# Head order of the softmax-denominator and reciprocal scratch rows, with the broadcast loads that read them

A Trainium2 kernel in raw Bass, reviewed for correctness before it was run.

## The reference

~~~python
import numpy as np
import jax
import jax.numpy as jnp
def _softmax(x, axis=-1):
    return jax.nn.softmax(x, axis=axis)
def _gelu(x):
    return jax.nn.gelu(x, approximate=True)
def _silu(x):
    return jax.nn.silu(x)
def _sigmoid(x):
    return jax.nn.sigmoid(x)
def _layernorm(x, axis=-1, eps=1e-05):
    m = jnp.mean(x, axis=axis, keepdims=True)
    v = jnp.var(x, axis=axis, keepdims=True)
    return (x - m) / jnp.sqrt(v + eps)
def _scatter_add(tgt, idx, src, axis=0):
    return tgt.at[idx].add(src)
def _segment_sum(src, seg, n):
    return jax.ops.segment_sum(src, seg, n)
kernel_name = 'mk_xattn_seq_d1_seqx_r4_954da3'
def setup_inputs(seed: int=0):
    np.random.seed(seed)
    _w = jnp.asarray
    def _rec_inputs():
        import jax
        import jax.numpy as jnp
        _rk = jax.random.key(seed)
        x = -0.0003929 + 0.9999 * jax.random.normal(jax.random.fold_in(_rk, 1), (16, 112, 1024), jnp.float32)
        _lenS = 112 - jax.random.randint(jax.random.fold_in(_rk, 7), (16,), 0, max(1, 112 // 4) + 1, jnp.int32)
        _lenS2 = 375 - jax.random.randint(jax.random.fold_in(_rk, 8), (16,), 0, max(1, 375 // 4) + 1, jnp.int32)
        _ctx_4096P = jax.random.normal(jax.random.fold_in(_rk, 11), (16, 16, 1024), jnp.float32)
        _ctx_4096c = jax.random.dirichlet(jax.random.fold_in(_rk, 511), 0.3 * jnp.ones((16,), jnp.float32), (16, 375))
        _ctx_4096t = jnp.einsum('bsk,bkd->bsd', _ctx_4096c, _ctx_4096P)
        _ctx_4096t = _ctx_4096t * jax.lax.rsqrt(jnp.mean(jnp.square(_ctx_4096t)) + 1e-12) * 0.953939
        ctx_4096 = 2.81802e-05 + 1.00001 * (_ctx_4096t + 0.3 * jax.random.normal(jax.random.fold_in(_rk, 611), (16, 375, 1024), jnp.float32))
        return (x, ctx_4096)
    x, ctx_4096 = _rec_inputs()
    def _L0_xattn_setup():
        import jax, jax.numpy as jnp
        import numpy as np
        H = 1024
        NH = 32
        NKV = 8
        HD = H // NH
        R = 16
        SCALING = 32.0 / 16.0
        def _lora_linear(x, W, A, B):
            return x @ W + SCALING * (x @ A @ B)
        key = jax.random.key(seed)
        ks = jax.random.split(key, 16)
        d = {'hidden_states': jax.random.normal(ks[0], (4, 256, H), jnp.float32), 'traces': jax.random.normal(ks[1], (4, 256, H), jnp.float32), 'Wq': jax.random.normal(ks[2], (H, H), jnp.float32) * 0.02, 'Aq': jax.random.normal(ks[3], (H, R), jnp.float32) * 0.02, 'Bq': jax.random.normal(ks[4], (R, H), jnp.float32) * 0.02, 'Wk': jax.random.normal(ks[5], (H, NKV * HD), jnp.float32) * 0.02, 'Ak': jax.random.normal(ks[6], (H, R), jnp.float32) * 0.02, 'Bk': jax.random.normal(ks[7], (R, NKV * HD), jnp.float32) * 0.02, 'Wv': jax.random.normal(ks[8], (H, NKV * HD), jnp.float32) * 0.02, 'Av': jax.random.normal(ks[9], (H, R), jnp.float32) * 0.02, 'Bv': jax.random.normal(ks[10], (R, NKV * HD), jnp.float32) * 0.02, 'Wo': jax.random.normal(ks[11], (H, H), jnp.float32) * 0.02, 'Ao': jax.random.normal(ks[12], (H, R), jnp.float32) * 0.02, 'Bo': jax.random.normal(ks[13], (R, H), jnp.float32) * 0.02}
        return d
    _L0_xattn_all = _L0_xattn_setup()
    _L0_xattn_in = {k: v for k, v in _L0_xattn_all.items() if k in ('Wq', 'Aq', 'Bq', 'Wk', 'Ak', 'Bk', 'Wv', 'Av', 'Bv', 'Wo', 'Ao', 'Bo')}
    del _L0_xattn_all
    return {'x': x, 'ctx_4096': ctx_4096, 'L0_xattn_Wq': _L0_xattn_in['Wq'], 'L0_xattn_Aq': _L0_xattn_in['Aq'], 'L0_xattn_Bq': _L0_xattn_in['Bq'], 'L0_xattn_Wk': _L0_xattn_in['Wk'], 'L0_xattn_Ak': _L0_xattn_in['Ak'], 'L0_xattn_Bk': _L0_xattn_in['Bk'], 'L0_xattn_Wv': _L0_xattn_in['Wv'], 'L0_xattn_Av': _L0_xattn_in['Av'], 'L0_xattn_Bv': _L0_xattn_in['Bv'], 'L0_xattn_Wo': _L0_xattn_in['Wo'], 'L0_xattn_Ao': _L0_xattn_in['Ao'], 'L0_xattn_Bo': _L0_xattn_in['Bo']}
def reference(x, ctx_4096, L0_xattn_Wq, L0_xattn_Aq, L0_xattn_Bq, L0_xattn_Wk, L0_xattn_Ak, L0_xattn_Bk, L0_xattn_Wv, L0_xattn_Av, L0_xattn_Bv, L0_xattn_Wo, L0_xattn_Ao, L0_xattn_Bo):
    import jax
    import jax.numpy as jnp
    def _L0_xattn_ref(hidden_states, traces, Wq, Aq, Bq, Wk, Ak, Bk, Wv, Av, Bv, Wo, Ao, Bo):
        import jax, jax.numpy as jnp
        import numpy as np
        H = 1024
        NH = 32
        NKV = 8
        HD = H // NH
        R = 16
        SCALING = 32.0 / 16.0
        def _lora_linear(x, W, A, B):
            return x @ W + SCALING * (x @ A @ B)
        bsz, q_len, _ = hidden_states.shape
        t_len = traces.shape[1]
        groups = NH // NKV
        q = _lora_linear(hidden_states, Wq, Aq, Bq).reshape(bsz, q_len, NH, HD)
        q = jnp.transpose(q, (0, 2, 1, 3))
        k = _lora_linear(traces, Wk, Ak, Bk).reshape(bsz, t_len, NKV, HD)
        v = _lora_linear(traces, Wv, Av, Bv).reshape(bsz, t_len, NKV, HD)
        k = jnp.transpose(k, (0, 2, 1, 3))
        v = jnp.transpose(v, (0, 2, 1, 3))
        k = jnp.repeat(k, groups, axis=1)
        v = jnp.repeat(v, groups, axis=1)
        scores = jnp.einsum('bhqd,bhtd->bhqt', q, k) / jnp.sqrt(jnp.asarray(HD, q.dtype))
        attn = jax.nn.softmax(scores, axis=-1)
        context = jnp.einsum('bhqt,bhtd->bhqd', attn, v)
        context = jnp.transpose(context, (0, 2, 1, 3)).reshape(bsz, q_len, H)
        out = _lora_linear(context, Wo, Ao, Bo)
        return hidden_states + out
    x = _L0_xattn_ref(x, ctx_4096, L0_xattn_Wq, L0_xattn_Aq, L0_xattn_Bq, L0_xattn_Wk, L0_xattn_Ak, L0_xattn_Bk, L0_xattn_Wv, L0_xattn_Av, L0_xattn_Bv, L0_xattn_Wo, L0_xattn_Ao, L0_xattn_Bo)
    return x
_drawn_inputs = setup_inputs
def setup_inputs(seed=0):
    import zlib
    import numpy as np
    out = dict(_drawn_inputs(seed))
    spreads = {}
    factors = {'L0_xattn_Aq': 8.0, 'L0_xattn_Bq': 8.0, 'L0_xattn_Ak': 8.0, 'L0_xattn_Bk': 8.0}
    for name, (base, spread) in spreads.items():
        noise = np.random.default_rng([zlib.crc32(name.encode()), seed]).standard_normal(out[name].shape)
        drawn = base * np.exp(spread * noise) if base else spread * noise
        out[name] = jnp.asarray(drawn.astype(out[name].dtype))
    for name, factor in factors.items():
        out[name] = (out[name] * factor).astype(out[name].dtype)
    return out
~~~

## The kernel before

This version passed the check below.

Parts that the change does not touch are left out, as marked.

~~~python
from contextlib import ExitStack
import concourse.bass as bass
from concourse import mybir
ALU = mybir.AluOpType
ACT = mybir.ActivationFunctionType
AX = mybir.AxisListType
F32 = mybir.dt.float32
F32R = mybir.dt.float32r
B, NQ, H = 16, 112, 1024
NT = 375
NH, NKV, HD = 32, 8, 32
R = 16
LORA = 32.0 / 16.0
P = 128
KC = H // P
HALVES = 2
JH = NKV // HALVES
RH = NH // NKV
QH = RH * NQ
KVW = NKV * HD
TC = 3
TR = NT // TC
NTE = NT + 1
QG = 4
GROUPS = B // QG
SM = 1.0 / float(HD) ** 0.5
ROWS = B * NQ
OT = ROWS // P
BANK = 512
WBLK = H
assert TR * TC == NT and QH <= BANK and OT * P == ROWS and GROUPS * QG == B
STK = 3 * HD
NS = TC * JH
NN = JH * RH
STM = STK + 1
NAT = 0
STB = 2
TURN = 3
VA, VB = 4, 5
CTX = 6
DEN = 7
S_IN_DEN = (3, 5, 7, 9, 11)
FOLD = 2
FOLD_O = 4
DENSE = 4
OUT = (4, 6)
PLAN = sorted(
# ... lines 48 to 53 left out
COST = {"S": QH, "P": 4 * QH, "D": 4 * QH, "N": NTE, "M": 2 * NQ, "V": 3 * KVW, "T": 2 * NT, "K": 3 * NTE,
        "W": 2 * BANK, "O": 6 * BANK}
LAG = 2
OLAG = 4
# ... lines 58 to 86 left out
def score_bank(i):
    return DEN if i in S_IN_DEN else STB
def at_least(eng, sem, n):
    if not isinstance(n, int) or n > 0:
        eng.wait_ge(sem, n)
def xattn_kernel(nc, x, ctxt, Wq, Aq, Bq, Wk, Ak, Bk, Wv, Av, Bv, Wo, Ao, Bo, out):
    stack = ExitStack()
    with stack:
# ... lines 95 to 112 left out
        r_cin = region(TC * H * 4)
        r_ks = region(2 * NKV * NTE * 4)
        r_v = region(2 * TC * KVW * 4)
        r_x = region(QG * H * 4 + 2 * QG * QH * 4)
        at = r_small
        ident, at = place("ident", [P, P], F32, at)
        ones, at = place("ones", [TR, HD], F32, at)
        maxima, at = place("maxima", [NQ, HALVES, JH * RH], F32, at)
        neg_max, at = place("neg_max", [JH * RH, HALVES, NQ], F32R, at)
        a_in, at = place("a_in", [P, KC, R], F32, at)
        a_dup, at = place("a_dup", [P, KC, 4, 32], F32, r_ab)
# ... lines 124 to 128 left out
        for par in range(2):
            qst[par], at = place(f"q_stack{par}", [P, NKV, QH], F32R, at)
        probs, at = place("probs", [TR, TC, JH, QH], F32, at)
        prob_sum, at = place("prob_sum", [TR, JH, QH], F32, at)
# ... lines 133 to 135 left out
        attn = [None, None]
        for h in range(HALVES):
            attn[h], at = place(f"attn{h}", [P, RH, NQ], F32, at)
        assert at <= r_kv
# ... lines 140 to 153 left out
        for par in range(2):
            kst[par], at = place(f"k_stack{par}", [P, NKV, NTE], F32R, at)
        at = r_v
        for par in range(2):
# ... lines 158 to 173 left out
        assert at <= top[0]
        at_raw, at_hi, at_lo, inv, res = ([None, None] for _ in range(5))
        at_raw[0], at = place("attn_rows0", [P, KC, P], F32, r_ab)
        inv[0], at = place("inv_tile0", [P, KC, P], F32, at)
        assert at <= r_w
        at_hi[0], at = place("attn_hi0", [P, KC, P], F32R, max(r_cin, r_ct + KC * H * 4))
# ... lines 180 to 183 left out
        at_lo[1], at = place("attn_lo1", [P, KC, P], F32R, at)
        assert at <= r_w + NKV * QH * 4
        inv[1], at = place("inv_tile1", [P, KC, P], F32, r_ks)
        res[1], at = place("residual1", [P, H], F32, at)
        res[0], at = place("residual0", [P, H], F32, r_ks + NKV * NTE * 4)
        ps = stack.enter_context(nc.psum_tensor("ps", [P, 8, BANK], F32))
        q_scr = nc.dram_tensor("q_scratch", [2, B, HALVES, P, QH], F32, kind="Internal").ap()
        at_scr = nc.dram_tensor("attn_scratch", [P, KC, ROWS], F32, kind="Internal").ap()
        den_scr = nc.dram_tensor("den_scratch", [NH, ROWS], F32, kind="Internal").ap()
        inv_scr = nc.dram_tensor("inv_scratch", [NH, ROWS], F32, kind="Internal").ap()
        def sem(name):
            return stack.enter_context(nc.semaphore(name))
# ... lines 196 to 206 left out
        b_lo = sem("b_lo")
        folded = sem("folded")
        w_summed = sem("w_summed")
        w_hi = sem("w_hi")
        w_lo = [sem("w_lo_dve"), sem("w_lo_pool")]
        x_loaded = [sem("x_loaded0"), sem("x_loaded1")]
        xt_turned = sem("xt_turned")
        xt_hi_set = sem("xt_hi_set")
        xt_lo_set = sem("xt_lo_set")
        q_done = sem("q_done")
        q_hi_set = sem("q_hi_set")
        q_lo_set = sem("q_lo_set")
        q_stored = sem("q_stored")
        ctx_loaded = sem("ctx_loaded")
        ct_turned = sem("ct_turned")
        ct_hi_set = sem("ct_hi_set")
        ct_lo_set = sem("ct_lo_set")
        k_done = sem("k_done")
        k_hi_set = sem("k_hi_set")
        k_lo_set = sem("k_lo_set")
        v_done = sem("v_done")
        v_set = sem("v_set")
        q_in = [[sem(f"q_in{h}{par}") for par in range(2)] for h in range(HALVES)]
        nat_done = sem("nat_done")
        max_done = sem("max_done")
        m_turned = sem("m_turned")
        m_neg = sem("m_neg")
        m_in = [sem("m_in0"), sem("m_in1")]
        st_done = sem("st_done")
        exp_done = sem("exp_done")
        pv_done = sem("pv_done")
        psum_added = sem("prob_sums")
        den_done = sem("den_done")
        den_copied = sem("den_copied")
        den_stored = sem("den_stored")
        den_in = sem("den_in")
        inv_set = sem("inv_set")
        inv_stored = sem("inv_stored")
        attn_set = sem("attn_set")
        attn_stored = [sem("attn_stored0"), sem("attn_stored1")]
        at_in = [sem("at_in0"), sem("at_in1")]
        res_in = [sem("res_in0"), sem("res_in1")]
        inv_in = [sem("inv_in0"), sem("inv_in1")]
        at_normal = sem("at_normal")
        at_hi_set = sem("at_hi_set")
        at_lo_set = sem("at_lo_set")
        o_done = sem("o_done")
        o_added = sem("o_added")
        out_stored = [sem("out_stored0"), sem("out_stored1")]
        block = stack.enter_context(nc.Block())
        x_rows = x.rearrange("b q n -> (b q) n")
        out_rows = out.rearrange("b q n -> (b q) n")
        def ct_bank(b, k):
            return NAT + k % 2 if isinstance(b, int) and b == 0 else TURN
        def q_bank(g, c):
            first = isinstance(g, int) and g == 0 and c in (2, 3)
            return CTX + c % 2 if first else DENSE + c % 2
        def natural(w):
            return w.rearrange("(k p) n -> k p n", p=P)
        W_ALL = [
            (Wq, Aq, Bq, H), (Wk, Ak, Bk, KVW), (Wv, Av, Bv, KVW), (Wo, Ao, Bo, H),
        ]
        W_O = 3
        FIRST_BLOCK = [0, KC, KC + 2, KC + 4, 2 * KC + 4]
        QKV_BLOCKS = FIRST_BLOCK[W_O]
        AB_LOADS = [16 * 5, 16 * 10, 16 * 15, 16 * (15 + NKV + 4)]
        RAW_LOADS = []
        for g in range(FIRST_BLOCK[4]):
            before = RAW_LOADS[g - 2] if g >= 2 else 0
            RAW_LOADS.append(before + 16 * (JH if g >= QKV_BLOCKS else 1))
        def lo_by_pool(g):
            return int(g % 2 == 1 and not KC <= g < QKV_BLOCKS)
        def lo_count(g):
            return sum(lo_by_pool(n) == lo_by_pool(g) for n in range(g + 1))
        def wait_lo(eng, g):
            eng.wait_ge(w_lo[lo_by_pool(g)], lo_count(g))
        def wait_qkv(eng):
            wait_lo(eng, QKV_BLOCKS - 1)
            wait_lo(eng, KC - 1)
        def w_block(w, n):
            if w == 0:
                return wq_hi[:, n, :], wq_lo[:, n, :]
            if w == W_O:
                return wo_hi[:, n, :], wo_lo[:, n, :]
            hi, lo = (wk_hi, wk_lo) if w == 1 else (wv_hi, wv_lo)
            return (t[:, 4 * n:4 * n + 4, :].rearrange("p k n -> p (k n)") for t in (hi, lo))
        def run_steps(eng, step, wo_factors):
            full = ({"A", "D", "V", "T", "N", "Q", "E1"}, {"A", "D", "G", "T", "K", "C", "N", "Q"})
            step(-1, 0, (set(), {"K"}))
            step(-1, 1, ({"V", "T", "N", "E1"}, {"T", "K", "C", "N"}))
            wo_factors()
            step(0, 0, (full[0] - {"D"}, full[1] - {"G"}))
            with eng.Fori(0, (B - 4) // 2) as pair:
                step(pair, 1, full)
                step(pair, 2, full)
            step(B // 2 - 2, 1, (full[0], full[1] - {"C"}))
            step(B // 2 - 1, 0, ({"A", "D", "V", "N", "E1"}, {"A", "D", "G", "N", "W0"}))
            step(B // 2 - 1, 1, ({"A", "D", "W1"}, {"A", "D", "G", "W2"}))
        def store_den(eng, n, b, h):
            eng.wait_ge(den_copied, n + 1)
            eng.dma_start(den_scr[h * NN:(h + 1) * NN, bass.ds(b * NQ, NQ)].rearrange("(j r) q -> j r q", j=JH),
                          den_sb[0:P:HD, :].rearrange("j (r q) -> j r q", r=RH)).then_inc(den_stored, 16)
        def load_den(eng, b):
            eng.dma_start(den_rows[:, :], den_scr[:, bass.ds(b * NQ, NQ)]).then_inc(den_in, 16)
        def store_inv(eng, b):
            eng.wait_ge(inv_set, b + 1)
            eng.dma_start(inv_scr[:, bass.ds(b * NQ, NQ)], inv_rows[:, :]).then_inc(inv_stored, 16)
        @block.sync
        def _(sp):
            def load_ab(w):
                W, A, Bm, width = W_ALL[w]
                if w:
                    sp.wait_ge(a_placed, w)
                    sp.wait_ge(b_lo, w)
                if w == W_O:
                    heads = A.rearrange("(g r d) e -> g d r e", g=NKV, r=RH)
                    for g in range(NKV):
                        half, j = g // JH, g % JH
                        sp.dma_start(a_in[j * HD:(j + 1) * HD, half * RH:(half + 1) * RH, :], heads[g]
                                     ).then_inc(ab_in, 16)
                else:
                    sp.dma_start(a_in[:, :, :], A.rearrange("(k p) r -> p k r", p=P)).then_inc(ab_in, 16)
                for quad in range(4):
                    sp.dma_start(b_in[32 * quad:32 * quad + R, 0:width], Bm).then_inc(ab_in, 16)
            def load_raw(w, n):
                W = W_ALL[w][0]
                g = FIRST_BLOCK[w] + n
                raw = raw2 if w == W_O else raw1
                if g >= 2:
                    sp.wait_ge(w_summed, g - 1)
                if w == W_O:
                    half, r = n // RH, n % RH
                    for j in range(JH):
                        row = ((half * JH + j) * RH + r) * HD
                        sp.dma_start(raw[g % 2][j * HD:(j + 1) * HD, :], W[row:row + HD, :]).then_inc(raw_in[g % 2], 16)
                elif w == 0:
                    sp.dma_start(raw[g % 2][:, :], W[n * P:(n + 1) * P, :]).then_inc(raw_in[g % 2], 16)
                else:
                    sp.dma_start(raw[g % 2][:, :].rearrange("p (k n) -> p k n", k=4),
                                 W[n * 4 * P:(n + 1) * 4 * P, :].rearrange("(k p) n -> p k n", p=P)
                                 ).then_inc(raw_in[g % 2], 16)
            def load_x(g):
                for half in range(2):
                    load_x_half(g, half)
            def load_x_half(g, half):
                cols = slice(half * H // 2, (half + 1) * H // 2)
                sp.dma_start(x_in[:, :, cols], x[bass.ds(g * QG, QG), :, cols].rearrange("b q n -> q b n")
                             ).then_inc(x_loaded[half], 16)
            def load_ctx(b):
                sp.dma_start(ctx_in[:, :, :],
                             ctxt[bass.ds(b, 1), :, :].rearrange("b (t p) n -> p (b t) n", p=TR)
                             ).then_inc(ctx_loaded, 16)
            sp.wait_ge(zeroed, 1)
            load_ab(0)
            load_x_half(0, 0)
            load_raw(0, 0)
            load_raw(0, 1)
            load_x_half(0, 1)
            for n in range(2, KC):
                load_raw(0, n)
            load_ab(1)
            for n in range(2):
                load_raw(1, n)
            def store_q(g, half):
                sp.wait_ge(q_lo_set, g * 2 * RH + (half + 1) * RH)
                for hl, t in ((0, qev_hi), (1, qev_lo)):
                    sp.dma_start(q_scr[hl, bass.ds(g * QG, QG), half, :, :].rearrange("b p n -> p b n"),
                                 t[:, :, :, :].bitcast(F32).rearrange("p b r q -> p b (r q)")
                                 ).then_inc(q_stored, 16)
            def next_x(g):
                sp.wait_ge(xt_turned, (g + 1) * KC)
                load_x(g + 1)
            next_x(0)
            store_q(0, 0)
            load_ab(2)
            for n in range(2):
                load_raw(2, n)
            store_q(0, 1)
            load_ctx(0)
            load_ab(W_O)
            with sp.Fori(1, GROUPS - 1) as g:
                next_x(g)
                store_q(g, 0)
                store_q(g, 1)
            store_q(GROUPS - 1, 0)
            store_q(GROUPS - 1, 1)
            def load_q(pair, off, h):
                b = 2 * pair + off
                for n, hl in enumerate((0, 1, 0)):
                    sp.dma_start(qst[off % 2][32 * n:32 * n + HD, h * JH:(h + 1) * JH, :].bitcast(F32),
                                 q_scr[hl, bass.ds(b, 1), h, :, :].rearrange("b (j d) n -> d (b j) n", d=HD)
                                 ).then_inc(q_in[h][off % 2], 16)
            sp.wait_ge(ct_turned, KC)
            load_ctx(1)
            sp.wait_ge(q_stored, GROUPS * HALVES * 32)
            sp.wait_ge(q_done, GROUPS * 2 * RH)
            for off in range(2):
                for h in range(HALVES):
                    load_q(0, off, h)
            def store_attn(b, h):
                sp.wait_ge(attn_set, 2 * b + h + 1)
                sp.dma_start(at_scr[:, h * RH:(h + 1) * RH, bass.ds(b * NQ, NQ)], attn[h][:, :, :]
                             ).then_inc(attn_stored[h], 16)
            def load_inv(t, par):
                heads = inv_scr.rearrange("(h j r) n -> j h r n", h=HALVES, j=JH)
                for j in range(JH):
                    for h in range(HALVES):
                        sp.dma_start(inv[par][j * HD:(j + 1) * HD, h * RH:(h + 1) * RH, :],
                                     heads[j, h, :, bass.ds(t * P, P)].partition_broadcast(HD)
                                     ).then_inc(inv_in[par], 16)
            def load_attn(pair, par):
                t = 2 * pair + par
                if isinstance(pair, int) and pair == 0:
                    for h in range(HALVES):
                        sp.wait_ge(attn_stored[h], 16 * 3)
                    sp.wait_ge(inv_stored, 16 * 3)
                else:
                    sp.wait_ge(at_lo_set, t - 1)
                sp.dma_start(at_raw[par][:, :, :], at_scr[:, :, bass.ds(t * P, P)]).then_inc(at_in[par], 16)
                load_inv(t, par)
            def load_residual(pair, par):
                if not isinstance(pair, int) or pair > 0:
                    sp.wait_ge(out_stored[par], 16 * pair)
                sp.dma_start(res[par][:, :], x_rows[bass.ds((2 * pair + par) * P, P), :]).then_inc(res_in[par], 16)
            def store_tile(pair, par):
                t = 2 * pair + par
                sp.wait_ge(o_added, 2 * t + 2)
                sp.dma_start(out_rows[bass.ds(t * P, P), :], res[par][:, :]).then_inc(out_stored[par], 16)
            def step(pair, off, has):
                b = 2 * pair + off
                for h in range(HALVES):
                    if "W0" in has[h]:
                        load_attn(0, 0)
                    if "W1" in has[h]:
                        sp.wait_ge(st_done, NS * 2 * (B - 1))
                        load_attn(0, 1)
                        load_residual(0, 1)
                    for kind, i, k in half_order(h, has[h]):
                        if kind == "A":
                            store_attn(b - 1 + h, 1 - h)
                        elif kind == "D":
                            store_den(sp, 2 * b + h - 1, b - 1 + h, 1 - h)
                            if "G" in has[h]:
                                load_den(sp, b - 1)
                        elif kind == "J":
                            store_inv(sp, b - 1)
                        elif kind == "K" and i == 1 and k == 0 and "C" in has[h]:
                            sp.wait_ge(ct_turned, (b + 3) * KC)
                            load_ctx(b + 3)
                        elif kind == "M":
                            sp.wait_ge(m_neg, 2 * (b + 1) + h + 1)
                            sp.dma_start(qst[(off + 1) % 2][STK:STM, h * JH:(h + 1) * JH, :].bitcast(F32)
                                         .rearrange("p j (r q) -> p (j r) q", r=RH),
                                         neg_max[:, h, :].bitcast(F32)).then_inc(m_in[h], 16)
                        elif kind == "W" and i + 1 in range(2, KC):
                            load_raw(W_O, i + 1)
                        elif kind == "E" and "Q" in has[h]:
                            sp.wait_ge(st_done, NS * (2 * b + h + 1))
                            load_q(pair, off + 2, h)
            def wo_factors():
                load_raw(W_O, 0)
                load_raw(W_O, 1)
            run_steps(sp, step, wo_factors)
            store_attn(B - 1, 1)
            sp.wait_ge(st_done, NS * 2 * B)
            load_residual(0, 0)
            for h in range(HALVES):
                sp.wait_ge(attn_stored[h], 16 * B)
            sp.wait_ge(inv_stored, 16 * (B - 1))
            with sp.Fori(0, OT // 2 - 2) as pair:
                for par in range(2):
                    load_attn(pair + 1, par)
                    store_tile(pair, par)
                    load_residual(pair + 1, par)
            for par in range(2):
                if par == 1:
                    sp.wait_ge(inv_stored, 16 * B)
                load_attn(OT // 2 - 1, par)
                store_tile(OT // 2 - 2, par)
                load_residual(OT // 2 - 1, par)
            for par in range(2):
                store_tile(OT // 2 - 1, par)
            for par in range(2):
                sp.wait_ge(out_stored[par], 16 * (OT // 2))
        @block.gpsimd
        def _(pool):
            def pool_lo(w, n):
                g = FIRST_BLOCK[w] + n
                pool.wait_ge(w_hi, g + 1)
                hi, lo = w_block(w, n)
                pool.tensor_tensor(lo, (wsum2 if w == W_O else wsum1)[g % 2][:, :], hi, ALU.subtract
                                   ).then_inc(w_lo[1], 1)
            pool.memset(b_in[:, :], 0.0).then_inc(zeroed, 1)
            pool.memset(ident[:, :], 0.0).then_inc(ident_set, 1)
            pool.wait_ge(ident_set, 1)
            pool.affine_select(out=ident[:, :], in_=ident[:, :], compare_op=ALU.not_equal, fill=1.0, base=0,
                               pattern=[[-1, P]], channel_multiplier=1).then_inc(ident_set, 1)
            pool.memset(ones[:, :], 1.0).then_inc(ident_set, 1)
            for n in range(1, KC, 2):
                pool_lo(0, n)
            wait_qkv(pool)
            for par in range(2):
                pool.memset(kst[par][STK:STM, :, :].bitcast(F32), 1.0).then_inc(ones_row, 1)
                pool.wait_ge(ones_row, par + 1)
            pool.wait_ge(q_done, GROUPS * 2 * RH)
            for par, t in enumerate((ct_hi, ct_lo)):
                pool.memset(t[:, :, NT:NTE].bitcast(F32), 0.0).then_inc(ones_row, 1)
                pool.wait_ge(ones_row, par + 3)
            def step(pair, off, has):
                b = 2 * pair + off
                for h in range(HALVES):
                    n = 2 * b + h
                    for kind, i, k in half_order(h, has[h]):
# ... lines 520 to 533 left out
        def _(pe):
# ... lines 535 to 597 left out
            def turn_ctx(b, k):
# ... lines 599 to 603 left out
                elif k == 0:
                    pe.wait_ge(k_lo_set, NKV * b)
                else:
                    pe.wait_ge(ct_lo_set, b * KC + k)
# ... lines 608 to 642 left out
            def step(pair, off, has):
                b = 2 * pair + off
                cur, nxt = off % 2, (off + 1) % 2
                for h in range(HALVES):
                    n = 2 * b + h
                    m = 2 * (b + 1) + h
                    for kind, i, k in half_order(h, has[h]):
                        if kind == "V":
                            if k == 0 and i == 0:
                                at_least(pe, k_lo_set, NKV * (b + 1) + JH)
                            dst = ps[0:TR, VA + i // 2, (i % 2) * KVW:(i % 2 + 1) * KVW]
                            rows = slice(i * TR, (i + 1) * TR)
                            pe.matmul(dst, ct_hi[:, k, rows], wv_hi[:, k, :], start=(k == 0 and i != 1), stop=False,
                                      skip_group_check=True)
                            pe.matmul(dst, ct_hi[:, k, rows], wv_lo[:, k, :], start=False, stop=False,
                                      skip_group_check=True)
                            mm = pe.matmul(dst, ct_lo[:, k, rows], wv_hi[:, k, :], start=False,
                                           stop=(k == KC - 1), skip_group_check=True)
                            if k == KC - 1 and i >= 1:
# ... lines 662 to 691 left out
                        elif kind == "N":
                            if i == 0:
                                pe.wait_ge(q_in[h][nxt], 48 * (pair + (off + 1) // 2 + 1))
                                pe.wait_ge(k_lo_set, JH * (m + 1))
                                at_least(pe, m_neg, m)
                            at_least(pe, max_done, NN * m + i - 1)
                            g, rr = h * JH + i // RH, i % RH
                            mm = pe.matmul(ps[0:NQ, NAT + i % 2, 0:NTE], qst[nxt][0:STK, g, rr * NQ:(rr + 1) * NQ],
                                           kst[nxt][0:STK, g, :], start=True, stop=True)
                            mm.then_inc(nat_done, 1)
                        elif kind == "M":
                            pe.wait_ge(max_done, NN * (m + 1))
                            pe.transpose(ps[0:JH * RH, NAT, 0:NQ], maxima[:, h, :], ident[0:NQ, 0:NQ]
                                         ).then_inc(m_turned, 1)
                        elif kind == "P":
# ... lines 707 to 710 left out
                            for j in range(JH):
                                g = h * JH + j
                                mm = pe.matmul(ps[HD * j:HD * (j + 1), CTX, 0:QH],
                                               v_sb[cur][:, i, g * HD:(g + 1) * HD], probs[:, i, j, :],
                                               start=(i == 0), stop=(i == TC - 1))
                            mm.then_inc(pv_done, 1)
# ... lines 717 to 733 left out
            def denominators(n):
                pe.wait_ge(psum_added, 2 * n + 2)
                for j in range(JH):
                    mm = pe.matmul(ps[HD * j:HD * (j + 1), DEN, 0:QH], ones[:, :], prob_sum[:, j, :],
                                   start=True, stop=True)
                mm.then_inc(den_done, 1)
# ... lines 740 to 761 left out
        def _(act):
# ... lines 763 to 790 left out
            def k_hi(b, par, half, j):
                act.wait_ge(k_done, 2 * b + half + 1)
                at_least(act, st_done, NS * (2 * (b - 2) + half + 1))
                for quad in range(2):
                    op = act.activation(kst[par][HD * quad:HD * (quad + 1), half * JH + j, :],
                                        ps[HD * j:HD * (j + 1), (VA, TURN)[half], 0:NTE], ACT.Copy)
                op.then_inc(k_hi_set, 1)
            ab_hi(0, FOLD)
# ... lines 799 to 827 left out
            def step(pair, off, has):
                b = 2 * pair + off
                cur, nxt = off % 2, (off + 1) % 2
                for h in range(HALVES):
                    n = 2 * b + h
                    m = 2 * (b + 1) + h
# ... lines 834 to 875 left out
            def wo_factors():
                act.wait_ge(q_stored, GROUPS * HALVES * 32)
                ab_hi(W_O, CTX)
            run_steps(act, step, wo_factors)
# ... lines 880 to 889 left out
        def _(dve):
# ... lines 891 to 898 left out
            def ab_lo(w, bank):
# ... lines 900 to 905 left out
                for quad in (1, 3):
                    rows = slice(32 * quad, 32 * quad + 32)
                    st = a_st[rows, :, :].rearrange("p k n -> p (k n)")
                    op = dve.scalar_tensor_tensor(out=st, in0=ps[rows, bank:bank + 2, :].rearrange("p a n -> p (a n)"),
                                                  scalar=LORA, in1=st, op0=ALU.mult, op1=ALU.subtract)
                op.then_inc(a_lo, 1)
# ... lines 912 to 935 left out
                dve.tensor_tensor(lo, (wsum2 if w == W_O else wsum1)[g % 2][:, :], hi, ALU.subtract
                                  ).then_inc(w_lo[0], 1)
            def x_lo(g, k):
                dve.wait_ge(xt_hi_set, g * KC + k + 1)
                dve.tensor_tensor(xt_lo[:, k, :], ps[:, NAT + k % 2, 0:QG * NQ], xt_hi[:, k, :], ALU.subtract
                                  ).then_inc(xt_lo_set, 1)
            def q_lo(g, c):
                dve.wait_ge(q_hi_set, g * 2 * RH + c + 1)
                dve.tensor_tensor(qev_lo[:, :, c % RH, :],
                                  ps[:, q_bank(g, c), 0:QG * NQ].rearrange("p (b q) -> p b q", b=QG),
                                  qev_hi[:, :, c % RH, :], ALU.subtract).then_inc(q_lo_set, 1)
            def ctx_lo(b, k):
                dve.wait_ge(ct_hi_set, b * KC + k + 1)
                dve.tensor_tensor(ct_lo[:, k, 0:NT], ps[:, ct_bank(b, k), 0:NT], ct_hi[:, k, 0:NT], ALU.subtract
                                  ).then_inc(ct_lo_set, 1)
            def k_lo(b, par, half, j):
                dve.wait_ge(k_hi_set, NKV * b + half * JH + j + 1)
                dve.tensor_tensor(kst[par][2 * HD:3 * HD, half * JH + j, :],
                                  ps[HD * j:HD * (j + 1), (VA, TURN)[half], 0:NTE],
                                  kst[par][0:HD, half * JH + j, :], ALU.subtract).then_inc(k_lo_set, 1)
            ab_place(0)
            ab_lo(0, FOLD)
            for k in range(KC):
                x_lo(0, k)
                block_sum(0, k, FOLD)
                if k:
                    block_lo(0, k - 1)
            block_lo(0, KC - 1)
            ab_place(1)
            q_lo(0, 0)
            q_lo(0, 1)
            ab_lo(1, FOLD)
            for c in range(2, 5):
                q_lo(0, c)
            for n in range(2):
                block_sum(1, n, FOLD)
                block_lo(1, n)
            ab_place(2)
            q_lo(0, 5)
            ab_lo(2, FOLD)
            q_lo(0, 6)
            for k in range(KC):
                x_lo(1, k)
                if k in (0, 5):
                    block_sum(2, k // 5, FOLD)
                    block_lo(2, k // 5)
            q_lo(0, 7)
            with dve.Fori(1, GROUPS - 1) as g:
                for c in range(2 * RH - 1):
                    q_lo(g, c)
                for k in range(KC):
                    x_lo(g + 1, k)
                q_lo(g, 2 * RH - 1)
            for c in range(2 * RH - 1):
                q_lo(GROUPS - 1, c)
            for k in range(KC):
                ctx_lo(0, k)
            q_lo(GROUPS - 1, 2 * RH - 1)
            ab_place(W_O)
            def invert(b):
                dve.wait_ge(den_in, 16 * (b + 1))
                at_least(dve, inv_stored, 16 * b)
                dve.reciprocal(inv_rows[:, :], den_rows[:, :]).then_inc(inv_set, 1)
            def copy_attn(b, n, h):
                dve.wait_ge(pv_done, TC * (n + 1))
                at_least(dve, attn_stored[h], 16 * b)
                dve.tensor_copy(attn[h][:, :, :].rearrange("p r q -> p (r q)"), ps[:, CTX, 0:QH]
                                ).then_inc(attn_set, 1)
            def step(pair, off, has):
                b = 2 * pair + off
                cur = off % 2
                for h in range(HALVES):
                    n = 2 * b + h
                    m = 2 * (b + 1) + h
                    for kind, i, k in half_order(h, has[h]):
                        if kind == "T":
                            ctx_lo(b + 2, i)
                        elif kind == "E0":
                            k_lo(b + 2, cur, 0, i)
                        elif kind == "E1":
                            k_lo(b + 1, (off + 1) % 2, 1, i)
                        elif kind == "N":
                            dve.wait_ge(nat_done, NN * m + i + 1)
                            dve.tensor_reduce(maxima[:, h, i:i + 1], ps[0:NQ, NAT + i % 2, 0:NT], AX.X,
                                              ALU.max).then_inc(max_done, 1)
                        elif kind == "I":
                            invert(b - 1)
                        elif kind == "A":
                            copy_attn(b - 1 + h, n - 1, 1 - h)
                        elif kind == "W":
                            block_sum(W_O, i, FOLD_O)
                            block_lo(W_O, i)
                            if i == 2:
                                normalise(0, 0)
                                split(0, 0)
                        elif kind == "O" and i == 2:
                            normalise(0, 1)
                            split(0, 1)
            def normalise(pair, par):
                dve.wait_ge(at_in[par], 16 * (pair + 1))
                dve.wait_ge(inv_in[par], 16 * NKV * (pair + 1))
                dve.tensor_tensor(at_raw[par][:, :, :], at_raw[par][:, :, :], inv[par][:, :, :], ALU.mult
                                  ).then_inc(at_normal, 1)
            def split(pair, par):
                dve.wait_ge(at_hi_set, 2 * pair + par + 1)
                dve.tensor_tensor(at_lo[par][:, :, :], at_raw[par][:, :, :], at_hi[par][:, :, :], ALU.subtract
                                  ).then_inc(at_lo_set, 1)
            def add_residual(pair, par):
                t = 2 * pair + par
                dve.wait_ge(res_in[par], 16 * (pair + 1))
                for m in range(2):
                    dve.wait_ge(o_done, 2 * t + m + 1)
                    part = res[par][:, m * BANK:(m + 1) * BANK]
                    bank = NAT if isinstance(pair, int) and t == 0 else OUT[par]
                    dve.tensor_tensor(part, ps[:, bank + m, :], part, ALU.add).then_inc(o_added, 1)
            def wo_factors():
                ab_lo(W_O, CTX)
            run_steps(dve, step, wo_factors)
            copy_attn(B - 1, 2 * B - 1, 1)
            invert(B - 1)
            for par in range(2):
                normalise(1, par)
                add_residual(0, par)
                split(1, par)
            with dve.Fori(1, OT // 2 - 1) as pair:
                for par in range(2):
                    normalise(pair + 1, par)
                    add_residual(pair, par)
                    split(pair + 1, par)
            for par in range(2):
                add_residual(OT // 2 - 1, par)
_INS = ['x', 'ctx_4096', 'L0_xattn_Wq', 'L0_xattn_Aq', 'L0_xattn_Bq', 'L0_xattn_Wk', 'L0_xattn_Ak', 'L0_xattn_Bk',
        'L0_xattn_Wv', 'L0_xattn_Av', 'L0_xattn_Bv', 'L0_xattn_Wo', 'L0_xattn_Ao', 'L0_xattn_Bo']
_OUTS = [((B, NQ, H), 'float32')]
def kernel(**inputs):
    import numpy as _np
    import concourse.bacc as _bacc
    from concourse import mybir as _mybir
    from concourse.bass_utils import run_bass_kernel_spmd as _run
    nc = _bacc.Bacc("TRN2", target_bir_lowering=False, num_devices=1)
    arrays, args = {}, []
    for name in _INS:
        a = _np.ascontiguousarray(inputs[name])
        arrays[f"in_{name}_dram"] = a
        args.append(nc.dram_tensor(f"in_{name}_dram", a.shape, _mybir.dt.from_np(a.dtype), kind="ExternalInput").ap())
    for i, (shape, dtype) in enumerate(_OUTS):
        dt = _mybir.dt.from_np(_np.dtype(dtype))
        args.append(nc.dram_tensor(f"out_{i}_dram", shape, dt, kind="ExternalOutput").ap())
    xattn_kernel(nc, *args)
    r = _run(nc, [arrays], core_ids=[0])
    return r.results[0]["out_0_dram"]
~~~

## The change

The denominators and their reciprocals pass through two DRAM scratch tensors, one row per head. The change orders those rows by partition group first, `(j h r)`, so that the eight rows needed by one 32-partition group of `inv` lie together. `load_inv` can then fill each group with one broadcast DMA over `KC` rows instead of two over `RH` rows, which halves the DMA count per output tile. The wait in `normalise` is lowered to match.

~~~diff
--- before.py
+++ after.py
@@ -303,9 +303,10 @@
             step(B // 2 - 1, 0, ({"A", "D", "V", "N", "E1"}, {"A", "D", "G", "N", "W0"}))
             step(B // 2 - 1, 1, ({"A", "D", "W1"}, {"A", "D", "G", "W2"}))
         def store_den(eng, n, b, h):
             eng.wait_ge(den_copied, n + 1)
-            eng.dma_start(den_scr[h * NN:(h + 1) * NN, bass.ds(b * NQ, NQ)].rearrange("(j r) q -> j r q", j=JH),
+            rows = den_scr.rearrange("(j h r) n -> h j r n", j=JH, h=HALVES)
+            eng.dma_start(rows[h, :, :, bass.ds(b * NQ, NQ)],
                           den_sb[0:P:HD, :].rearrange("j (r q) -> j r q", r=RH)).then_inc(den_stored, 16)
         def load_den(eng, b):
             eng.dma_start(den_rows[:, :], den_scr[:, bass.ds(b * NQ, NQ)]).then_inc(den_in, 16)
         def store_inv(eng, b):
@@ -407,14 +408,12 @@
                 sp.wait_ge(attn_set, 2 * b + h + 1)
                 sp.dma_start(at_scr[:, h * RH:(h + 1) * RH, bass.ds(b * NQ, NQ)], attn[h][:, :, :]
                              ).then_inc(attn_stored[h], 16)
             def load_inv(t, par):
-                heads = inv_scr.rearrange("(h j r) n -> j h r n", h=HALVES, j=JH)
                 for j in range(JH):
-                    for h in range(HALVES):
-                        sp.dma_start(inv[par][j * HD:(j + 1) * HD, h * RH:(h + 1) * RH, :],
-                                     heads[j, h, :, bass.ds(t * P, P)].partition_broadcast(HD)
-                                     ).then_inc(inv_in[par], 16)
+                    sp.dma_start(inv[par][j * HD:(j + 1) * HD, :, :],
+                                 inv_scr[j * KC:(j + 1) * KC, bass.ds(t * P, P)].partition_broadcast(HD)
+                                 ).then_inc(inv_in[par], 16)
             def load_attn(pair, par):
                 t = 2 * pair + par
                 if isinstance(pair, int) and pair == 0:
                     for h in range(HALVES):
@@ -1032,9 +1031,9 @@
                             normalise(0, 1)
                             split(0, 1)
             def normalise(pair, par):
                 dve.wait_ge(at_in[par], 16 * (pair + 1))
-                dve.wait_ge(inv_in[par], 16 * NKV * (pair + 1))
+                dve.wait_ge(inv_in[par], 16 * JH * (pair + 1))
                 dve.tensor_tensor(at_raw[par][:, :, :], at_raw[par][:, :, :], inv[par][:, :, :], ALU.mult
                                   ).then_inc(at_normal, 1)
             def split(pair, par):
                 dve.wait_ge(at_hi_set, 2 * pair + par + 1)
~~~

## The check

The check is the build for the chip, then a run in the instruction-level simulator with its race detector on. The run must end, and the outputs must be finite and agree with the reference within bounds. The ways it can end:

A. it passes
B. a data race: two accesses to the same memory (SBUF, PSUM or DRAM) that nothing orders, a PSUM bank conflict among them
C. a semaphore race: a wait that different increments can meet, or an increment or clear that is not ordered with a wait and can change what the wait sees
D. deadlock or hang: instructions wait on each other for ever, whether the build finds the cycle, the simulator stops, or the run times out
E. NaN or inf turns up in an output or on the way
F. wrong values: finite, but they differ from the reference by more than the check allows
G. a read of memory that was never written or still holds another tile's data, or an access out of bounds
H. the build refuses the kernel: no space, an operand or instruction that the hardware rules do not allow, or a check of the builder such as low-precision accumulation
I. the chip stops the program with an error

## The review, before the run

**Row layout, the main risk.** A denominator in `den_sb` sits at partition 32j, column (r q), for a given half h.
- `store_den` now writes it through `den_scr.rearrange("(j h r) n -> h j r n", j=JH, h=HALVES)`. With JH=4, HALVES=2 and RH=4 this is row 8j+4h+r.
- `load_den` copies all 32 rows into `den_rows`, `invert` is an elementwise `reciprocal`, and `store_inv` writes all 32 rows back. None of these depends on row order.
- `load_inv` reads `inv_scr[j * KC:(j + 1) * KC, ...]`. These are rows 8j to 8j+7, so its middle index is 4h+r.
- The numerator goes to `at_scr[:, h * RH:(h + 1) * RH, ...]` from `attn[h]`, whose partitions are 32j+d. `at_raw` therefore also has partition group j and middle index 4h+r.

Every reciprocal meets its own head. The old `(h j r)` order appears in no other shown line.

**Shapes and AP forms.**
- The `store_den` destination is [4, 4, 112] with steps 8·ROWS, ROWS and 1. The source is `den_sb[0:P:HD, :]` viewed as [4, 4, 112].
- The `load_inv` destination is [32, 8, 128]. The source is [8, 128] with `partition_broadcast(HD)`, giving [32, 8, 128].
- Rearranging and then indexing with integers and a `bass.ds` was already done by the removed `heads[j, h, :, bass.ds(t * P, P)]`. `h` is a Python integer in the shown calls, so a dynamic offset occurs only in the column.

**Semaphore `inv_in[par]`.** Each `load_inv` now issues JH=4 DMAs of 16, which is 64 per tile. `normalise` waits for `16 * JH * (pair + 1)`: 64, 128, up to 448 for seven pairs. All four DMAs are needed to reach each value. The next load into the same parity waits `at_lo_set >= t - 1`, which follows the previous `normalise` and `split` of that parity. Increments of two trips therefore cannot mix, and `inv[par]` is not overwritten while it is read.

**Order on `den_scr`.** `load_den(b-1)` has no wait of its own. It follows `store_den(sp, 2b, b, 0)`, which waits `den_copied >= 2b+1`. If the hidden copy into the single `den_sb` waits for the earlier store, as reuse of that buffer requires, store 2b-1 has landed by then. The change leaves this chain alone. The store still in flight touches the columns of b, while the load reads those of b-1. The row sets now interleave, but the columns stay disjoint. The old store and load also overlapped as address ranges, so a bounding-range test would already have flagged them.

**Order on `inv_scr`.** Tiles 0 and 1 need batches 0 to 2, and the wait is `inv_stored >= 48`. Tiles 2 to 12 end at column 1664, below 15·112=1680, and run after `16 * (B - 1)`. Tile 13 waits for `16 * B`. The columns read per tile are unchanged.

**Buffer reuse.** The four new DMAs cover exactly the bytes of `inv[par]` that the eight old ones covered, from the same place in SP's program. The waits protecting the aliased regions, such as `st_done` before `load_attn(0, 1)`, still stand.

**Uninitialised reads.** For one batch, the h=0 and h=1 stores fill rows {0-3, 8-11, 16-19, 24-27} and {4-7, 12-15, 20-23, 28-31}. All 32 rows are written before `load_den`.

**Deadlock.** No wait was added, and the only threshold changed drops together with its increments. PSUM and the arithmetic are untouched.

**Least trusted place.** The hidden tail must store the last denominators, for batch 15 and half 1. It could have spelled out the old row order itself, or waited on `inv_in` with the old count. `store_den`, `load_den` and `store_inv` take an engine argument, which suggests the tail calls these shared helpers. The only shown reader of `inv` is `normalise`.

Chances: A 0.94, B 0.015, C 0.005, D 0.01, E 0.003, F 0.017, G 0.003, H 0.006, I 0.001.

Forecast: A

## The result

The version passed the check.

## Which parts matter

Each of these was run through the same check:

- the change without its part at lines 307 to 307 (from `eng.dma_start(den_scr[h * NN:(h + 1) * NN, bass.ds(b * NQ, NQ)].rearra`) of the kernel before: gave wrong values ("output 0 (16, 112, 1024): relative error 9.798e-02 (under 2e-2 is asked for); farthest at (14, 97, 552): 1.2123216390609741 for 2.1963284015655518")
- the change without its part at lines 411 to 416 (from `heads = inv_scr.rearrange("(h j r) n -> j h r n", h=HALVES, j=JH)`) of the kernel before: failed with a data race ("RaceCondition: Single-core race (core 0) / READ(inv_tile0_98) without proper synchronization with prior op WRITE(inv_tile0_98) that updates inv_in0 to 144, but this READ only waited on inv_in0 >= 128. The prior op is SDMA packets on HWDGE queue of SP (qSPDynamicHW) engines 0,1,2,3,4,5,6,7,8,9,10,11,12,13,14,15 (#353 on engine 0). / Prior Instruction I-582 :  SP DMACopy out=[dt.float32@inv_tile0_98_set:[[1024, 32], [128, 4], [1, 128]], R64[SP_bcreg0_lo:SP_bcreg0_hi]] in=[dt.float32@inv_scratch_set:R[SP_tmp_579][[0, 32], [1792, 4], [1, 128]], R64[SP_bcreg0")
- the change without its part at lines 1036 to 1036 (from `dve.wait_ge(inv_in[par], 16 * NKV * (pair + 1))`) of the kernel before: deadlocked ("DeadlockException: Deadlock detected! / simulate(): machine quiescent with 34 timeline(s) still parked — deadlock: /   core 0 I-4014: parked on DeviceAcquire { device: Engine { engine: PE, component: WAIT_STAGE }, role: OTHER, parts: DeviceParts { mask: 65535, mode: 0 } }")

## Why

**The rows and their reader agree.** `store_den` now writes through `den_scr.rearrange("(j h r) n -> h j r n", j=JH, h=HALVES)`, so group j, half h, member r goes to row 8j+4h+r. `load_den`, the elementwise `reciprocal` in `invert` and `store_inv` keep all 32 rows in the same order. `load_inv` takes `inv_scr[j * KC:(j + 1) * KC, ...]`, whose middle index is 4h+r. The numerator has the same index, because `store_attn` writes `at_scr[:, h * RH:(h + 1) * RH, ...]`.

The run without the `store_den` part decides this point. The rows then stay at 16h+4j+r while the reader expects 8j+4h+r. The two agree only where j = 3h, which is (h=0, j=0) and (h=1, j=3). So 8 of 32 heads keep their own reciprocal and 24 take another head's. Nothing is unwritten and every value is finite, so the only sign was "relative error 9.798e-02 (under 2e-2 is asked for)".

**The wait is exact.** Each `load_inv` issues JH=4 DMAs of 16, so `inv_in[par]` reaches 64·(pair+1). `normalise` asks for `16 * JH * (pair + 1)`, the same number. Trips do not mix: from tile 2 on, `load_attn` for tile t waits `sp.wait_ge(at_lo_set, t - 1)`, so tile t-2 has been normalised and split before the same parity is loaded again.

Both ways of getting this count wrong were run.
- **Too low.** With the old `load_inv` kept, a tile issues 8 DMAs, or 128. `normalise(1, 0)` waits for 64·2 = 128, a value the first tile of that parity alone already supplies. The ninth DMA brings the count to 144. The tool said exactly this: the write "updates inv_in0 to 144, but this READ only waited on inv_in0 >= 128". The first tile's wait, 64 of 128, was also short. Why the report names the second is not settled.
- **Too high.** With the old wait kept, `normalise(0, 0)` asks for 128, but `load_attn(0, 0)` supplies only 64. The next increments of `inv_in[0]` come from `load_attn(1, 0)`. In SP's program that stands after `run_steps`, and it waits `at_lo_set` >= 1, which `split(0, 0)` raises. On DVE, `split(0, 0)` comes just after `normalise(0, 0)`. SP does not even come that far: `store_attn(B - 1, 1)`, ahead of that load, needs the last `copy_attn`, which DVE issues after `normalise(0, 0)`. DVE is the waiter, and SP, the holder, cannot get past waits that only DVE can satisfy. The run deadlocked. The printed line names PE, so this cycle is read from the code rather than from the message.

**Scratch ordering is unchanged.** `load_den`, `store_inv` and their waits are as before. The two halves of a batch write rows {0–3, 8–11, 16–19, 24–27} and {4–7, 12–15, 20–23, 28–31}, so all 32 rows are filled. Consecutive batches use disjoint columns. The waits that protect `den_sb` and `den_rows` are partly in lines left out; the passing run found no race there.

**What the evidence does not settle.** Each run left out one part. Leaving out the `load_inv` and wait parts together, which by count should give wrong rows only, was not run. No timing is shown, so the gain from halving the DMAs per tile is not shown.

## On a chip

No chip run is shown, nor any timing of the fewer, larger broadcast DMAs. The Trainium skill's page "DMA: Bandwidth & Descriptors" warns that DMAs sharing a semaphore can meet an intermediate count early; by the code, `normalise` waits for the full total of the four in flight, so that hazard should not arise on `inv_in`. The same question for `den_stored` rests on waits in lines that are left out.

## The review in hindsight

The forecast was right. Two steps decided it: carrying a general head (j, h, r) through both tensors to reach 4h+r on the numerator and the reciprocal, and counting 4·16 = 64 per tile against `16 * JH * (pair + 1)`. The runs with a part left out broke at exactly these two points.

The review was also right to ask whether increments of two trips could mix, and closed it with `at_lo_set >= t - 1`. On `den_scr` the main ground was the disjoint columns of b and b-1. The remark that the old store and load "also overlapped as address ranges, so a bounding-range test would already have flagged them" covers the case of a detector that compares bounding ranges, since the kernel before passed.

The least trusted place, the hidden tail, turned out consistent. That was a fair thing to hold open, since those lines are not printed.

## What to carry to other kernels

When the row order of a scratch tensor changes, carry a general element's index from the writer through every copy to the last reader and compare it with its partner operand. One fixed element is not enough: head 0 has the same row in both orders here. A half-done reorder can give finite wrong values, as the first run shows. When several DMAs are merged into one, recount the increments per trip and change the wait with them: too low a wait was a race and too high a wait a deadlock here. Treat writer, reader and wait as one change, since leaving out any one of the three failed in a different way.
